# A change to a kernel

A Trainium2 kernel in Tile for eight cores. Each change is traced through the code before it is run; then its result is given, and at the end why.

## The inputs

From the reference program:

~~~python
kernel_name = 'mk_sandwich_d1_jaxref_r4_856e08'
~~~

The reference program's inputs, by name, type and shape, before any split over the cores:

~~~text
L0_attn_hidden_states: bfloat16 [4, 1024, 512]
L0_attn_W_in: bfloat16 [512, 2048]
L0_attn_b_in: bfloat16 [2048]
L0_attn_conv_w: bfloat16 [4, 1024]
L0_attn_conv_b: bfloat16 [1024]
L0_attn_W_x: bfloat16 [1024, 160]
L0_attn_W_dt: bfloat16 [128, 1024]
L0_attn_b_dt: bfloat16 [1024]
L0_attn_W_out: bfloat16 [1024, 512]
L0_attn_b_out: bfloat16 [512]
L0_attn_a_log: bfloat16 [1024, 16]
L0_attn_d_param: bfloat16 [1024]
L0_ffn_SU_ug: bfloat16 [512]
L0_ffn_SU_dp: bfloat16 [2048]
L0_ffn_Wscale_ug: bfloat16 [4096]
L0_ffn_Wscale_dp: bfloat16 [512]
L0_ffn_W_up: bfloat16 [2048, 512]
L0_ffn_W_gate: bfloat16 [2048, 512]
L0_ffn_W_down: bfloat16 [512, 2048]
~~~

## The kernel

This version passes the check below. Lines that stand in the diff are not repeated here, as marked.

~~~python
import numpy as np
import ml_dtypes
from concourse import mybir
import concourse.bass as bass
AF = mybir.ActivationFunctionType
ALU = mybir.AluOpType
BF = mybir.dt.bfloat16
F32 = mybir.dt.float32
G = [list(range(8))]
W8 = ("core_a", "core_b", "hbm")
EPS = 1e-5
def input_shard_spec():
    return {
        "L0_attn_conv_w": (None, W8),
        "L0_attn_conv_b": (W8,),
        "L0_attn_W_x": (W8, None),
        "L0_attn_W_dt": (None, W8),
        "L0_attn_b_dt": (W8,),
        "L0_attn_a_log": (W8, None),
        "L0_attn_d_param": (W8,),
        "L0_ffn_W_up": (W8, None),
        "L0_ffn_W_gate": (W8, None),
        "L0_ffn_W_down": (W8, None),
        "L0_ffn_Wscale_dp": (W8,),
    }
def _had(n):
    h = np.array([[1.0]], dtype=np.float32)
    while h.shape[0] < n:
        h = np.block([[h, h], [h, -h]])
    return h
def kernel(tc, ins, outs):
    nc = tc.nc
    out = outs[0]
    I = {k.split("_", 2)[2]: v for k, v in ins.items()}
    x = I["hidden_states"]
    consts = np.zeros((128, 320), dtype=np.float32)
    consts[:, 0:128] = np.eye(128)
    consts[:, 128:256] = _had(128)
    consts[np.arange(128), 256 + np.arange(128) % 64] = 1.0
    table = nc.inline_tensor(consts.astype(ml_dtypes.bfloat16), name="consts")
    H4 = _had(4)
    pid = nc.sync.partition_id()
    from contextlib import ExitStack
    with ExitStack() as es:
        cp = es.enter_context(tc.sbuf_pool(name="cp", bufs=1))
        wp = es.enter_context(tc.sbuf_pool(name="wp", bufs=2))
        psm = es.enter_context(tc.psum_pool(name="psm", bufs=2))
        psd = es.enter_context(tc.psum_pool(name="psd", bufs=2))
        psy = es.enter_context(tc.psum_pool(name="psy", bufs=1))
        dp = es.enter_context(tc.tile_pool(name="dp", bufs=2, space=bass.MemoryType.DRAM))
# ... lines 51 to 178 stand in the diff
            for r in range(8):
# ... lines 180 to 406 stand in the diff
~~~

## The check

Each version is built for the chip and then run in the instruction-level simulator with its race detector on. The run must end, and the outputs must be finite and agree with the reference within bounds. A version can fail by a data race, a semaphore race, a deadlock, NaN or inf, wrong values, a read of memory that it has not written, or a refusal by the build. The simulator fills memory that was never written with NaN and refuses most reads of bytes that still belong to an earlier tile. Tile gives a tile its slot at its first write; tiles of one tag take their slots in the order in which the code first writes them, while other ready work may be reordered; a deadlock over slots is found when the kernel is built.

## Change 1, to the kernel above

~~~diff
--- before.py
+++ after.py
@@ -51,128 +51,153 @@
         def misc(name, dt=F32, n=512):
             return psm.tile([128, n], dt, name=name, tag="misc")
         cst = cp.tile([128, 320], BF, name="cst")
-        nc.sync.dma_start(out=cst[:], in_=table[:])
+        nc.scalar.dma_start(out=cst[:], in_=table[:])
         ident, had, mask = cst[:, 0:128], cst[:, 128:256], cst[:, 256:320]
         xo = cp.tile([128, 4, 512], BF, name="xo")
-        for h in range(2):
-            nc.sync.dma_start(
-                out=xo[64 * h:64 * h + 64, :, :],
-                in_=x[:, bass.ds(pid * 64 + 512 * h, 64), :].rearrange("b q f -> q b f"),
-            )
-        wi = cp.tile([128, 4, 256], BF, name="wi")
-        for g in range(2):
-            nc.sync.dma_start(
-                out=wi[:, :, 128 * g:128 * g + 128],
-                in_=I["W_in"][:, bass.ds(pid * 128 + 1024 * g, 128)].rearrange("(c p) d -> p c d", p=128),
-            )
-        bi = cp.tile([128, 2], BF, name="bi")
-        for g in range(2):
-            nc.sync.dma_start(out=bi[:, g:g + 1], in_=I["b_in"][bass.ds(pid * 128 + 1024 * g, 128)].rearrange("(p o) -> p o", o=1))
+        for b0, b1 in ((0, 1), (1, 4)):
+            for h in range(2):
+                nc.sync.dma_start(
+                    out=xo[64 * h:64 * h + 64, b0:b1, :],
+                    in_=x[b0:b1, bass.ds(pid * 64 + 512 * h, 64), :].rearrange("b q f -> q b f"),
+                )
+            if b0 == 0:
+                wi = cp.tile([128, 4, 256], BF, name="wi")
+                bi = cp.tile([128, 2], BF, name="bi")
+                for g in range(2):
+                    nc.sync.dma_start(
+                        out=wi[:, :, 128 * g:128 * g + 128],
+                        in_=I["W_in"][:, bass.ds(pid * 128 + 1024 * g, 128)].rearrange("(c p) d -> p c d", p=128),
+                    )
+                for g in range(2):
+                    nc.sync.dma_start(out=bi[:, g:g + 1], in_=I["b_in"][bass.ds(pid * 128 + 1024 * g, 128)].rearrange("(p o) -> p o", o=1))
         vec = cp.tile([128, 7], BF, name="vec")
-        nc.sync.dma_start(out=vec[:, 0:4], in_=I["conv_w"][:, :].rearrange("k d -> d k"))
+        nc.scalar.dma_start(out=vec[:, 0:4], in_=I["conv_w"][:, :].rearrange("k d -> d k"))
         for j, k in enumerate(("conv_b", "b_dt", "d_param")):
-            nc.sync.dma_start(out=vec[:, 4 + j:5 + j], in_=I[k][:].rearrange("(p o) -> p o", o=1))
+            nc.scalar.dma_start(out=vec[:, 4 + j:5 + j], in_=I[k][:].rearrange("(p o) -> p o", o=1))
         wx = cp.tile([128, 160], BF, name="wx")
-        nc.sync.dma_start(out=wx[:], in_=I["W_x"][:, :])
+        nc.scalar.dma_start(out=wx[:], in_=I["W_x"][:, :])
         wdt = cp.tile([128, 128], BF, name="wdt")
         nc.sync.dma_start(out=wdt[:], in_=I["W_dt"][:, :])
         alog = cp.tile([128, 16], BF, name="alog")
         nc.sync.dma_start(out=alog[:], in_=I["a_log"][:, :])
         wo = cp.tile([128, 8, 512], BF, name="wo")
-        nc.sync.dma_start(out=wo[:], in_=I["W_out"][:, :].rearrange("(c p) f -> p c f", p=128))
         bo = cp.tile([1, 512], BF, name="bo")
-        nc.sync.dma_start(out=bo[:], in_=I["b_out"][:].rearrange("(o f) -> o f", o=1))
-        wu = wp.tile([128, 4, 512], BF, name="wu", tag="act", bufs=3)
-        for g, k in enumerate(("W_up", "W_gate")):
-            nc.sync.dma_start(out=wu[:, 2 * g:2 * g + 2, :], in_=I[k][:, :].rearrange("(i p) f -> p i f", p=128))
-        wdn = wp.tile([64, 2048], BF, name="wdn", tag="act", bufs=3)
-        nc.sync.dma_start(out=wdn[:], in_=I["W_down"][:, :])
+        wuwd = wp.tile([128, 4096], BF, name="wuwd", tag="og", bufs=1)
+        wu = wuwd[:, 0:2048].rearrange("p (i f) -> p i f", i=4)
+        wdn = wuwd[0:64, 2048:4096]
         fv = cp.tile([128, 38], BF, name="fv")
-        nc.sync.dma_start(out=fv[:, 0:4], in_=I["SU_ug"][:].rearrange("(c p) -> p c", p=128))
-        nc.sync.dma_start(out=fv[:, 4:20], in_=I["SU_dp"][:].rearrange("(c p) -> p c", p=128))
-        nc.sync.dma_start(out=fv[:, 20:36], in_=I["Wscale_ug"][0:2048].rearrange("(c p) -> p c", p=128))
-        nc.sync.dma_start(out=fv[:, 36:38], in_=I["Wscale_ug"][bass.ds(pid * 256 + 2048, 256)].rearrange("(c p) -> p c", p=128))
         wsd = cp.tile([64, 1], BF, name="wsd")
-        nc.sync.dma_start(out=wsd[:], in_=I["Wscale_dp"][:].rearrange("(p o) -> p o", o=1))
+        def late_loads_1():
+            for g, k in enumerate(("W_up", "W_gate")):
+                nc.sync.dma_start(out=wu[:, 2 * g:2 * g + 2, :], in_=I[k][:, :].rearrange("(i p) f -> p i f", p=128))
+            nc.sync.dma_start(out=fv[:, 36:38], in_=I["Wscale_ug"][bass.ds(pid * 256 + 2048, 256)].rearrange("(c p) -> p c", p=128))
+            nc.sync.dma_start(out=wdn, in_=I["W_down"][:, :])
+            nc.sync.dma_start(out=wsd[:], in_=I["Wscale_dp"][:].rearrange("(p o) -> p o", o=1))
+        def late_loads_2():
+            nc.sync.dma_start(out=fv[:, 0:4], in_=I["SU_ug"][:].rearrange("(c p) -> p c", p=128))
+            nc.sync.dma_start(out=fv[:, 4:20], in_=I["SU_dp"][:].rearrange("(c p) -> p c", p=128))
+            nc.sync.dma_start(out=fv[:, 20:36], in_=I["Wscale_ug"][0:2048].rearrange("(c p) -> p c", p=128))
+            nc.sync.dma_start(out=bo[:], in_=I["b_out"][:].rearrange("(o f) -> o f", o=1))
+            for j in range(4):
+                nc.sync.dma_start(out=wo[:, 2 * j:2 * j + 2, :], in_=I["W_out"][256 * j:256 * j + 256, :].rearrange("(c p) f -> p c f", p=128))
         nhalf = cp.tile([128, 4], F32, name="nhalf")
         nc.vector.memset(nhalf[:], -0.5)
         ones = cp.tile([1, 128], BF, name="ones")
         nc.vector.memset(ones[:], 1.0)
-        def layernorm_stats(src, tag):
-            st = wp.tile([128, 6], F32, name="st", tag=tag + "st")
-            mv = wp.tile([128, 2], F32, name="mv", tag=tag + "mv")
-            ve = wp.tile([128, 1], F32, name="ve", tag=tag + "ve")
-            rs = wp.tile([128, 1], F32, name="rs", tag=tag + "rs")
-            nc.vector.bn_stats(st[:], src)
-            nc.vector.bn_aggr(mv[:], st[:])
-            nc.vector.tensor_scalar(ve[:], mv[:, 1:2], EPS, None, ALU.add)
-            nc.gpsimd.tensor_tensor(rs[:], ve[:], nhalf[:, 0:1], ALU.pow)
-            return mv, rs
-        def ln1(b):
-            mv, rs = layernorm_stats(xo[:, b, :], "l1")
-            xn = wp.tile([128, 512], BF, name="xn", tag="xn", bufs=1)
-            nc.vector.tensor_scalar(xn[:], xo[:, b, :], mv[:, 0:1], rs[:, 0:1], ALU.subtract, ALU.mult)
-            return xn
-        vecf = cp.tile([128, 7], F32, name="vecf")
-        nc.vector.tensor_copy(vecf[:], vec[:])
-        diag = cp.tile([128, 5, 128], BF, name="diag")
-        for j in range(4):
-            nc.vector.tensor_scalar(diag[:, j, :], ident, vecf[:, j:j + 1], None, ALU.mult)
-        nc.vector.tensor_scalar(diag[:, 4, :], ident, vecf[:, 6:7], None, ALU.mult)
-        A = cp.tile([128, 16], F32, name="A")
         hid = [cp.tile([128, 1027], BF, name=f"hid{i}") for i in range(2)]
         for hh in hid:
             nc.vector.memset(hh[:, 0:3], 0.0)
+        pay = cp.tile([128, 256], BF, name="pay")
+        nc.vector.memset(pay[:, 128:256], 0.0)
+        vecf = cp.tile([128, 7], F32, name="vecf")
+        diag = cp.tile([128, 5, 128], BF, name="diag")
+        A = cp.tile([128, 16], F32, name="A")
+        mean1 = cp.tile([128, 4], F32, name="mean1")
+        nmean1 = cp.tile([128, 4], F32, name="nmean1")
+        rstd1 = cp.tile([128, 4], F32, name="rstd1")
         S = {}
-        def phase_a(b):
-            xn = ln1(b)
-            yield
+        W = {}
+        def small(name, n=1):
+            return wp.tile([128, n], F32, name=name, tag=name)
+        def ln1_stats(b0, b1):
+            v1 = small("v1", 4)
+            for b in range(b0, b1):
+                st = small("st", 6)
+                mv = small("mv", 2)
+                nc.vector.bn_stats(st[:], xo[:, b, :])
+                nc.vector.bn_aggr(mv[:], st[:])
+                nc.vector.tensor_copy(mean1[:, b:b + 1], mv[:, 0:1])
+                nc.vector.tensor_scalar(v1[:, b:b + 1], mv[:, 1:2], EPS, None, ALU.add)
+            nc.gpsimd.tensor_tensor(rstd1[:, b0:b1], v1[:, b0:b1], nhalf[:, b0:b1], ALU.pow)
+            nc.vector.tensor_scalar(nmean1[:, b0:b1], mean1[:, b0:b1], -1.0, None, ALU.mult)
+        def collective(key, outs_, sems=1):
+            c = tc.collective(replica_groups=G, shared_outs=[t[:] for t in outs_], sems=sems)
+            S[key] = (c, c.__enter__())
+            return S[key][1]
+        def close(key):
+            S.pop(key)[0].__exit__(None, None, None)
+        def a_norm(b):
+            xn = wp.tile([128, 512], BF, name="xn", tag="xn", bufs=1)
+            nc.vector.tensor_scalar(xn[:], xo[:, b, :], mean1[:, b:b + 1], rstd1[:, b:b + 1], ALU.subtract, ALU.mult)
             pt = psm.tile([128, 4, 128], BF, name="pt", tag="misc")
             for c in range(4):
                 nc.tensor.transpose(pt[:, c, :], xn[:, 128 * c:128 * c + 128], ident)
             xt = wp.tile([128, 4, 128], BF, name="xt", tag="xt", bufs=1)
             nc.scalar.copy(xt[:], pt[:])
-            xg = wp.tile([128, 8, 4, 128], BF, name="xg", tag="xg", bufs=1)
-            with tc.collective(replica_groups=G, shared_outs=[xg[:]], sems=1) as cc:
-                inc = cc.remote_dma_broadcast_einops(
-                    xg[:].rearrange("p r c q -> p r (c q)"), xt[:].rearrange("p c q -> p (c q)"),
-                    remote_sem=cc.sems[0], repeat="R p f -> S p R f")
-                cc.wait_inc(cc.sems[0], inc, acquire=[xg[:]])
-            yield
-            hd = hid[b % 2]
+            S["xt", b] = xt
+        def c1_ready(b):
+            S["xg", b] = wp.tile([128, 8, 4, 128], BF, name="xg", tag="xg", bufs=1)
+            collective("c1", [S["xg", b]])
+        def c1_go(b):
+            cc, xg = S["c1"][1], S["xg", b]
+            inc = cc.remote_dma_broadcast_einops(
+                xg[:].rearrange("p r c q -> p r (c q)"), S.pop(("xt", b))[:].rearrange("p c q -> p (c q)"),
+                remote_sem=cc.sems[0], repeat="R p f -> S p R f")
+            cc.wait_inc(cc.sems[0], inc, acquire=[xg[:]])
+            close("c1")
+        def a_hid(b):
+            hd, xg = hid[b % 2], S["xg", b]
             for h in range(2):
                 ph = misc("ph")
                 for c in range(4):
                     nc.tensor.matmul(ph[:].rearrange("p (r q) -> p r q", r=8), wi[:, c, 0:128],
                                      xg[:, :, c, 64 * h:64 * h + 64], start=c == 0, stop=c == 3)
                 nc.scalar.activation(hd[:, 3 + 512 * h:515 + 512 * h], ph[:], AF.Identity, bias=bi[:, 0:1])
-            yield
-            cv = wp.tile([128, 8, 2, 64], BF, name="cv", tag="cv")
-            sg = wp.tile([128, 1024], BF, name="sg", tag="sg")
+        def a_conv(b):
+            hd = hid[b % 2]
+            cv = S["cv", b] = wp.tile([128, 8, 2, 64], BF, name="cv", tag="cv")
             for h in range(2):
                 pc = misc("pc")
                 for k in range(4):
                     nc.tensor.matmul(pc[:], diag[:, k, :], hd[:, k + 512 * h:k + 512 * h + 512], start=k == 0, stop=k == 3)
                 nc.scalar.activation(cv[:, :, h, :], pc[:].rearrange("p (s q) -> p s q", s=8), AF.Silu, bias=vec[:, 4:5])
-            yield
-            xp = wp.tile([128, 8, 160], BF, name="xp", tag="xp", bufs=1)
-            cvr = cv[:].rearrange("p s h q -> p s (h q)")
+        def a_gate(b):
+            xg = S.pop(("xg", b))
+            sg = S["sg", b] = wp.tile([128, 1024], BF, name="sg", tag="sg")
+            for h in range(2):
+                pg = misc("pg")
+                for c in range(4):
+                    nc.tensor.matmul(pg[:].rearrange("p (r q) -> p r q", r=8), wi[:, c, 128:256],
+                                     xg[:, :, c, 64 * h:64 * h + 64], start=c == 0, stop=c == 3)
+                nc.scalar.activation(sg[:, 512 * h:512 * h + 512], pg[:], AF.Silu, bias=bi[:, 1:2])
+        def a_xp(b):
+            xp = S["xp", b] = wp.tile([128, 8, 160], BF, name="xp", tag="xp", bufs=1)
+            cvr = S["cv", b][:].rearrange("p s h q -> p s (h q)")
             for s0, s1 in ((0, 3), (3, 6), (6, 8)):
                 pp = misc("pp")
                 for s in range(s0, s1):
                     nc.tensor.matmul(pp[:, 160 * (s - s0):160 * (s - s0) + 160], cvr[:, s, :], wx[:], start=True, stop=True)
                 nc.scalar.copy(xp[:, s0:s1, :].rearrange("p s f -> p (s f)"), pp[:, 0:160 * (s1 - s0)])
-            xr = wp.tile([128, 8, 160], BF, name="xr", tag="xr", bufs=1)
-            with tc.collective(replica_groups=G, shared_outs=[xr[:]], sems=1) as cc:
-                inc = cc.remote_dma_broadcast_einops(xr[:], xp[:], remote_sem=cc.sems[0], rearrange="R p S f -> S p R f")
-                cc.wait_inc(cc.sems[0], inc, acquire=[xr[:]])
-            for h in range(2):
-                pg = misc("pg")
-                for c in range(4):
-                    nc.tensor.matmul(pg[:].rearrange("p (r q) -> p r q", r=8), wi[:, c, 128:256],
-                                     xg[:, :, c, 64 * h:64 * h + 64], start=c == 0, stop=c == 3)
-                nc.scalar.activation(sg[:, 512 * h:512 * h + 512], pg[:], AF.Silu, bias=bi[:, 1:2])
-            yield
+        def c2_ready(b):
+            S["xr", b] = wp.tile([128, 8, 160], BF, name="xr", tag="xr", bufs=1)
+            collective("c2", [S["xr", b]])
+        def c2_go(b):
+            cc, xr = S["c2"][1], S["xr", b]
+            inc = cc.remote_dma_broadcast_einops(xr[:], S.pop(("xp", b))[:], remote_sem=cc.sems[0], rearrange="R p S f -> S p R f")
+            cc.wait_inc(cc.sems[0], inc, acquire=[xr[:]])
+            close("c2")
+        def a_red(b):
+            xr = S.pop(("xr", b))
             pr = misc("pr")
             for r in range(8):
                 nc.tensor.matmul(pr[:, 0:128], xr[:, r, 0:128], ident, start=r == 0, stop=r == 7)
@@ -180,227 +205,391 @@
                 nc.tensor.matmul(pr[0:16, 128:256], xr[:, r, 144:160], ident, start=r == 0, stop=r == 7)
             for r in range(8):
                 nc.tensor.matmul(pr[:, 256:272], ident, xr[:, r, 128:144], start=r == 0, stop=r == 7)
-            pay = wp.tile([128, 256], BF, name="pay", tag="pay", bufs=1)
-            nc.vector.memset(pay[:, 128:256], 0.0)
             nc.scalar.copy(pay[:, 0:128], pr[:, 0:128])
             nc.scalar.copy(pay[0:16, 128:256], pr[0:16, 128:256])
-            bd = wp.tile([128, 16, 64], BF, name="bd", tag="bd", bufs=1)
+            bd = S["bd", b] = wp.tile([128, 16, 64], BF, name="bd", tag="bd", bufs=1)
             nc.vector.tensor_tensor(bd[:], pr[:, 256:272, None].to_broadcast([128, 16, 64]),
                                     mask[:, None, :].to_broadcast([128, 16, 64]), ALU.mult)
-            pyg = wp.tile([128, 8, 256], BF, name="pyg", tag="pyg", bufs=1)
-            bdg = [wp.tile([128, 8, 4, 64], BF, name="bdg", tag="bdg", bufs=5) for _ in range(4)]
-            with tc.collective(replica_groups=G, shared_outs=[pyg[:]] + [t[:] for t in bdg], sems=5) as cc:
-                i0 = cc.remote_dma_broadcast_einops(pyg[:], pay[:], remote_sem=cc.sems[0], repeat="R p f -> S p R f")
-                i1 = [cc.remote_dma_broadcast_einops(
-                    bdg[j][:].rearrange("p r n t -> p r (n t)"), bd[:, 4 * j:4 * j + 4, :].rearrange("p n t -> p (n t)"),
-                    remote_sem=cc.sems[1 + j], repeat="R p f -> S p R f") for j in range(4)]
-                cc.wait_inc(cc.sems[0], i0, acquire=[pyg[:]])
-                for j in range(4):
-                    cc.wait_inc(cc.sems[1 + j], i1[j], acquire=[bdg[j][:]])
-            cd = dp.tile([16, 1024], BF, name="cd", tag="cd")
+        def c3_ready(b):
+            S["pyg", b] = wp.tile([128, 8, 256], BF, name="pyg", tag="pyg", bufs=1)
+            S["bdg", b] = [wp.tile([128, 8, 4, 64], BF, name="bdg", tag="bdg", bufs=5) for _ in range(4)]
+            collective("c3", [S["pyg", b]] + S["bdg", b], sems=5)
+        def c3_go(b):
+            cc, pyg, bdg, bd = S["c3"][1], S["pyg", b], S["bdg", b], S.pop(("bd", b))
+            i0 = cc.remote_dma_broadcast_einops(pyg[:], pay[:], remote_sem=cc.sems[0], repeat="R p f -> S p R f")
+            i1 = [cc.remote_dma_broadcast_einops(
+                bdg[j][:].rearrange("p r n t -> p r (n t)"), bd[:, 4 * j:4 * j + 4, :].rearrange("p n t -> p (n t)"),
+                remote_sem=cc.sems[1 + j], repeat="R p f -> S p R f") for j in range(4)]
+            cc.wait_inc(cc.sems[0], i0, acquire=[pyg[:]])
+            for j in range(4):
+                cc.wait_inc(cc.sems[1 + j], i1[j], acquire=[bdg[j][:]])
+            close("c3")
+        def a_cd(b):
+            pyg = S["pyg", b]
+            cd = S["cd", b] = dp.tile([16, 1024], BF, name="cd", tag="cd")
             for h in range(2):
                 nc.sync.dma_start(
                     out=cd[:, 512 * h:512 * h + 512].rearrange("n (r q) -> n r q", r=8),
                     in_=pyg[0:16, :, 128 + 64 * h:192 + 64 * h])
-            cb = []
-            for j in range(8):
-                t = wp.tile([128, 2, 1024], BF, name="cb", tag="cb", bufs=6)
-                nc.sync.dma_start(
-                    out=t[:].rearrange("p n t -> p (n t)"),
-                    in_=cd[2 * j:2 * j + 2, :].rearrange("n t -> (n t)").rearrange("(o f) -> o f", o=1).to_broadcast([128, 2048]))
-                cb.append(t)
-            yield
-            dl = wp.tile([128, 1024], F32, name="dl", tag="dl")
+        def a_cb(b, j):
+            t = S["cb", b, j] = wp.tile([128, 2, 1024], BF, name="cb", tag="cb", bufs=5)
+            nc.sync.dma_start(
+                out=t[:].rearrange("p n t -> p (n t)"),
+                in_=S["cd", b][2 * j:2 * j + 2, :].rearrange("n t -> (n t)").rearrange("(o f) -> o f", o=1).to_broadcast([128, 2048]))
+        def a_delta(b):
+            pyg = S["pyg", b]
+            dl = S["dl", b] = wp.tile([128, 1024], F32, name="dl", tag="dl")
             for h in range(2):
                 pd = misc("pd")
                 nc.tensor.matmul(pd[:].rearrange("p (r q) -> p r q", r=8), wdt[:], pyg[:, :, 64 * h:64 * h + 64], start=True, stop=True)
                 nc.scalar.activation(dl[:, 512 * h:512 * h + 512], pd[:], AF.Softplus, bias=vec[:, 5:6])
-            dx = wp.tile([128, 8, 2, 64], BF, name="dx", tag="dx", bufs=1)
-            nc.vector.tensor_tensor(dx[:].rearrange("p r h q -> p h r q"), dl[:].rearrange("p (h r q) -> p h r q", h=2, r=8),
-                                    cv[:].rearrange("p r h q -> p h r q"), ALU.mult)
-            yield
+        def a_dx(b):
+            dx = S["dx", b] = wp.tile([128, 8, 2, 64], BF, name="dx", tag="dx", bufs=1)
+            nc.vector.tensor_tensor(dx[:].rearrange("p r h q -> p h r q"), S["dl", b][:].rearrange("p (h r q) -> p h r q", h=2, r=8),
+                                    S["cv", b][:].rearrange("p r h q -> p h r q"), ALU.mult)
+        def a_dxt(b):
             px = psm.tile([128, 8, 128], BF, name="px", tag="misc")
-            dxr = dx[:].rearrange("p r h q -> p r (h q)")
+            dxr = S.pop(("dx", b))[:].rearrange("p r h q -> p r (h q)")
             for r in range(8):
                 nc.tensor.transpose(px[:, r, :], dxr[:, r, :], ident)
-            dxt = wp.tile([128, 8, 128], BF, name="dxt", tag="dxt")
+            dxt = S["dxt", b] = wp.tile([128, 8, 128], BF, name="dxt", tag="dxt")
             nc.scalar.copy(dxt[:], px[:])
-            S[b] = (dl, dxt, bdg, cb, cv, sg)
-            yield
-        W = {}
-        def prep_ffn():
-            wos = wp.tile([128, 4, 2, 256], BF, name="wos", tag="act", bufs=3)
+        def p_up_scale():
             wsg = cp.tile([128, 2], F32, name="wsg")
             nc.vector.tensor_scalar(wsg[:], fv[:, 36:38], float(512 ** -0.5), None, ALU.mult)
             for i in range(2):
-                nc.gpsimd.tensor_scalar(wu[:, 2 + i, :], wu[:, 2 + i, :], wsg[:, i:i + 1], None, ALU.mult)
+                nc.vector.tensor_scalar(wu[:, 2 + i, :], wu[:, 2 + i, :], wsg[:, i:i + 1], None, ALU.mult)
+        def p_up_t():
+            wos = S["wos"] = wp.tile([128, 4, 2, 256], BF, name="wos", tag="act", bufs=2)
             for i in range(4):
                 pw = psm.tile([128, 4, 128], BF, name="pw", tag="misc")
                 for c in range(4):
                     nc.tensor.transpose(pw[:, c, :], wu[:, i, 128 * c:128 * c + 128], ident)
                 nc.scalar.copy(wos[:, :, i // 2, 128 * (i % 2):128 * (i % 2) + 128], pw[:])
-            yield
-            wug = cp.tile([128, 8, 4, 2, 256], BF, name="wug")
-            with tc.collective(replica_groups=G, shared_outs=[wug[:]], sems=1) as cc:
-                inc = cc.remote_dma_broadcast_einops(
-                    wug[:].rearrange("p r c g i -> p r (c g i)"), wos[:].rearrange("p c g i -> p (c g i)"),
-                    remote_sem=cc.sems[0], repeat="R p f -> S p R f")
-                cc.wait_inc(cc.sems[0], inc, acquire=[wug[:]])
-            yield
+        def c6_ready():
+            W["wug"] = cp.tile([128, 8, 4, 2, 256], BF, name="wug")
+            collective("c6", [W["wug"]])
+        def c6_go():
+            cc, wug = S["c6"][1], W["wug"]
+            inc = cc.remote_dma_broadcast_einops(
+                wug[:].rearrange("p r c g i -> p r (c g i)"), S.pop("wos")[:].rearrange("p c g i -> p (c g i)"),
+                remote_sem=cc.sems[0], repeat="R p f -> S p R f")
+            cc.wait_inc(cc.sems[0], inc, acquire=[wug[:]])
+            close("c6")
+        def p_dn_scale():
             wsf = cp.tile([64, 1], F32, name="wsf")
             nc.vector.tensor_copy(wsf[:], wsd[:])
-            nc.gpsimd.tensor_scalar(wdn[:], wdn[:], wsf[:, 0:1], None, ALU.mult)
+            nc.vector.tensor_scalar(wdn, wdn, wsf[:, 0:1], None, ALU.mult)
+        def p_dn_t():
             pw = psm.tile([128, 16, 64], BF, name="pw2", tag="misc")
             for c in range(16):
                 nc.tensor.transpose(pw[:, c, :], wdn[:, 128 * c:128 * c + 128], ident[0:64, 0:64])
-            b0 = wp.tile([128, 1024], F32, name="b0", tag="act", bufs=3)
-            b1 = wp.tile([128, 1024], F32, name="b1", tag="act", bufs=3)
+            b0 = S["b0"] = wp.tile([128, 1024], F32, name="b0", tag="act", bufs=2)
             nc.scalar.copy(b0[:], pw[:].rearrange("p c o -> p (c o)"))
-            bb = wp.tile([128, 1024], BF, name="bb", tag="fo")
+        def p_dn_fly(eng):
+            b0 = S.pop("b0")
+            b1 = wp.tile([128, 1024], F32, name="b1", tag="da", bufs=3)
+            bb = S["bb"] = wp.tile([128, 1024], BF, name="bb", tag="fo", bufs=1)
             src, dst = b0, b1
             for s in range(4):
                 hh = 64 << s
                 d = bb if s == 3 else dst
                 sv = src[:].rearrange("p (a two f) -> p a two f", two=2, f=hh)
                 dv = d[:].rearrange("p (a two f) -> p a two f", two=2, f=hh)
-                nc.gpsimd.tensor_tensor(dv[:, :, 0, :], sv[:, :, 0, :], sv[:, :, 1, :], ALU.add)
-                nc.gpsimd.tensor_tensor(dv[:, :, 1, :], sv[:, :, 0, :], sv[:, :, 1, :], ALU.subtract)
+                eng.tensor_tensor(dv[:, :, 0, :], sv[:, :, 0, :], sv[:, :, 1, :], ALU.add)
+                eng.tensor_tensor(dv[:, :, 1, :], sv[:, :, 0, :], sv[:, :, 1, :], ALU.subtract)
                 src, dst = d, src
-                yield
+        def p_dn_h():
             rsc = cp.tile([128, 16], F32, name="rsc")
             nc.vector.tensor_tensor(rsc[:], fv[:, 4:20], fv[:, 20:36], ALU.mult)
             nc.vector.tensor_scalar(rsc[:], rsc[:], float(2.0 ** -10), None, ALU.mult)
-            wdo = wp.tile([128, 16, 64], BF, name="wdo", tag="fo")
+            wdo = S["wdo"] = wp.tile([128, 16, 64], BF, name="wdo", tag="x1", bufs=1)
+            bb = S.pop("bb")
             for h in range(2):
                 ph = misc("phd")
                 nc.tensor.matmul(ph[:], had, bb[:, 512 * h:512 * h + 512], start=True, stop=True)
                 nc.vector.tensor_tensor(wdo[:, 8 * h:8 * h + 8, :], ph[:].rearrange("p (c o) -> p c o", c=8),
                                         rsc[:, 8 * h:8 * h + 8, None].to_broadcast([128, 8, 64]), ALU.mult)
-            wdg = cp.tile([128, 8, 16, 64], BF, name="wdg")
-            with tc.collective(replica_groups=G, shared_outs=[wdg[:]], sems=1) as cc:
-                inc = cc.remote_dma_broadcast_einops(
-                    wdg[:].rearrange("p r c o -> p r (c o)"), wdo[:].rearrange("p c o -> p (c o)"),
-                    remote_sem=cc.sems[0], repeat="R p f -> S p R f")
-                cc.wait_inc(cc.sems[0], inc, acquire=[wdg[:]])
-            yield
+        def c7_ready():
+            W["wdg"] = cp.tile([128, 8, 16, 64], BF, name="wdg")
+            collective("c7", [W["wdg"]])
+        def c7_go():
+            cc, wdg = S["c7"][1], W["wdg"]
+            inc = cc.remote_dma_broadcast_einops(
+                wdg[:].rearrange("p r c o -> p r (c o)"), S.pop("wdo")[:].rearrange("p c o -> p (c o)"),
+                remote_sem=cc.sems[0], repeat="R p f -> S p R f")
+            cc.wait_inc(cc.sems[0], inc, acquire=[wdg[:]])
+            close("c7")
+        def p_hsu():
             suf = cp.tile([128, 8], F32, name="suf")
             nc.vector.tensor_copy(suf[:, 0:4], fv[:, 0:4])
             nc.vector.tensor_scalar(suf[:, 4:8], fv[:, 0:4], -1.0, None, ALU.mult)
-            hsu = cp.tile([128, 8, 128], BF, name="hsu")
+            hsu = W["hsu"] = cp.tile([128, 8, 128], BF, name="hsu")
             for j in range(8):
-                nc.gpsimd.tensor_scalar(hsu[:, j, :], had, suf[:, j:j + 1], None, ALU.mult)
-            W.update(wug=wug, wdg=wdg, hsu=hsu)
-            yield
-        def phase_f(b):
-            yg = S.pop(("yg", b))
-            yr = wp.tile([128, 8, 128], BF, name="yr", tag="yr", bufs=1)
-            with tc.collective(replica_groups=G, shared_outs=[yr[:]], sems=1) as cc:
-                inc = cc.remote_dma_broadcast_einops(yr[:], yg[:], remote_sem=cc.sems[0], rearrange="R p S f -> S p R f")
-                cc.wait_inc(cc.sems[0], inc, acquire=[yr[:]])
-            yield
-            po = misc("po")
+                nc.vector.tensor_scalar(hsu[:, j, :], had, suf[:, j:j + 1], None, ALU.mult)
+        def p_wo():
+            ws = cp.tile([128, 8], F32, name="ws")
+            nc.vector.tensor_reduce(ws[:], wo[:], mybir.AxisListType.X, ALU.add)
+            nc.vector.tensor_scalar(ws[:], ws[:], 1.0 / 512, None, ALU.mult)
+            for r in range(8):
+                nc.vector.tensor_scalar(wo[:, r, :], wo[:, r, :], ws[:, r:r + 1], None, ALU.subtract)
+            bs = cp.tile([1, 1], F32, name="bs")
+            nc.vector.tensor_reduce(bs[:], bo[:], mybir.AxisListType.X, ALU.add)
+            nc.vector.tensor_scalar(bs[:], bs[:], 1.0 / 512, None, ALU.mult)
+            nc.vector.tensor_scalar(bo[:], bo[:], bs[:, 0:1], None, ALU.subtract)
+        def rstd_of(ss, tag):
+            ve = small(tag + "e")
+            rs = small(tag + "r")
+            nc.vector.tensor_scalar(ve[:], ss[:], 1.0 / 512, EPS, ALU.mult, ALU.add)
+            nc.gpsimd.tensor_tensor(rs[:], ve[:], nhalf[:, 0:1], ALU.pow)
+            return rs
+        def c4_ready(b):
+            S["yr", b] = wp.tile([128, 8, 128], BF, name="yr", tag="yr", bufs=1)
+            collective("c4", [S["yr", b]])
+        def c4_go(b):
+            cc, yr = S["c4"][1], S["yr", b]
+            inc = cc.remote_dma_broadcast_einops(yr[:], S.pop(("yg", b))[:], remote_sem=cc.sems[0], rearrange="R p S f -> S p R f")
+            cc.wait_inc(cc.sems[0], inc, acquire=[yr[:]])
+            close("c4")
+        def f_out(b):
+            yr = S.pop(("yr", b))
+            po = S["po", b] = misc("po")
             nc.tensor.matmul(po[:], ones[:], bo[:], start=True, stop=False)
             for r in range(8):
                 nc.tensor.matmul(po[:], yr[:, r, :], wo[:, r, :], start=False, stop=r == 7)
-            mv, rs = layernorm_stats(po[:], "l2")
-            x1 = wp.tile([128, 512], F32, name="x1", tag="x1", bufs=1)
-            nc.vector.tensor_scalar(x1[:], po[:], mv[:, 0:1], rs[:, 0:1], ALU.subtract, ALU.mult)
-            nc.vector.tensor_tensor(x1[:], x1[:], xo[:, b, :], ALU.add)
-            yield
-            mv, rs = layernorm_stats(x1[:], "l3")
+            jk = wp.tile([128, 512], BF, name="jk", tag="sf")
+            ss = small("ss2")
+            nc.scalar.activation(jk[:], po[:], AF.Square, accum_out=ss[:])
+            S["rs2", b] = rstd_of(ss, "l2")
+        def f_x1(b):
+            x1 = S["x1", b] = wp.tile([128, 512], F32, name="x1", tag="x1", bufs=1)
+            nc.vector.scalar_tensor_tensor(x1[:], S.pop(("po", b))[:], S.pop(("rs2", b))[:, 0:1], xo[:, b, :], ALU.mult, ALU.add)
+            jk = wp.tile([128, 512], BF, name="jk", tag="sf")
+            ss = small("ss3")
+            nc.scalar.activation(jk[:], x1[:], AF.Square, bias=nmean1[:, b:b + 1], accum_out=ss[:])
+            S["rs3", b] = rstd_of(ss, "l3")
+        def f_xm(b):
             xm = wp.tile([128, 512], BF, name="xm", tag="xm", bufs=1)
-            nc.vector.tensor_scalar(xm[:], x1[:], mv[:, 0:1], rs[:, 0:1], ALU.subtract, ALU.mult)
+            nc.vector.tensor_scalar(xm[:], S["x1", b][:], mean1[:, b:b + 1], S.pop(("rs3", b))[:, 0:1], ALU.subtract, ALU.mult)
             pt = psm.tile([128, 4, 128], BF, name="pt2", tag="misc")
             for c in range(4):
                 nc.tensor.transpose(pt[:, c, :], xm[:, 128 * c:128 * c + 128], ident)
-            xt = wp.tile([128, 4, 128], BF, name="xt2", tag="xt2", bufs=1)
+            xt = S["xt2", b] = wp.tile([128, 4, 128], BF, name="xt2", tag="xt2", bufs=1)
             nc.scalar.copy(xt[:], pt[:])
+        def f_had(b):
+            xt = S.pop(("xt2", b))
             ph = misc("phx")
             for k in range(4):
                 for c in range(4):
                     nc.tensor.matmul(ph[:, 128 * k:128 * k + 128], W["hsu"][:, c + (0 if H4[k, c] > 0 else 4), :],
                                      xt[:, c, :], start=c == 0, stop=c == 3)
-            hx = wp.tile([128, 4, 128], BF, name="hx", tag="hx", bufs=1)
+            hx = S["hx", b] = wp.tile([128, 4, 128], BF, name="hx", tag="hx", bufs=1)
             nc.scalar.copy(hx[:], ph[:].rearrange("p (k q) -> p k q", k=4))
-            yield
-            act = wp.tile([128, 16, 128], BF, name="act", tag="act", bufs=3)
-            for grp in range(4):
-                pgu = []
-                for g in (1, 0):
-                    pq = misc("pq")
-                    for j in range(4):
-                        ch = 4 * grp + j
-                        for c in range(4):
-                            nc.tensor.matmul(pq[:, 128 * j:128 * j + 128],
-                                             W["wug"][:, ch // 2, c, g, 128 * (ch % 2):128 * (ch % 2) + 128],
-                                             hx[:, c, :], start=c == 0, stop=c == 3)
-                    pgu.append(pq)
-                sf = wp.tile([128, 512], BF, name="sf", tag="sf")
-                nc.scalar.activation(sf[:], pgu[0][:], AF.Silu)
-                nc.vector.tensor_tensor(act[:, 4 * grp:4 * grp + 4, :].rearrange("p c q -> p (c q)"), pgu[1][:], sf[:], ALU.mult)
-                yield
-            pf = misc("pf")
+            S["act", b] = wp.tile([128, 16, 128], BF, name="act", tag="act", bufs=2)
+        def f_gu(b, grp):
+            hx, act = S["hx", b], S["act", b]
+            pgu = []
+            for g in (1, 0):
+                pq = misc("pq")
+                for j in range(4):
+                    ch = 4 * grp + j
+                    for c in range(4):
+                        nc.tensor.matmul(pq[:, 128 * j:128 * j + 128],
+                                         W["wug"][:, ch // 2, c, g, 128 * (ch % 2):128 * (ch % 2) + 128],
+                                         hx[:, c, :], start=c == 0, stop=c == 3)
+                pgu.append(pq)
+            sf = wp.tile([128, 512], BF, name="sf", tag="sf")
+            nc.scalar.activation(sf[:], pgu[0][:], AF.Silu)
+            nc.vector.tensor_tensor(act[:, 4 * grp:4 * grp + 4, :].rearrange("p c q -> p (c q)"), pgu[1][:], sf[:], ALU.mult)
+        def f_down(b):
+            act = S.pop(("act", b))
+            pf = S["pf", b] = misc("pf")
             for c in range(16):
                 nc.tensor.matmul(pf[:].rearrange("p (r o) -> p r o", r=8), act[:, c, :], W["wdg"][:, :, c, :], start=c == 0, stop=c == 15)
-            mv, rs = layernorm_stats(pf[:], "l4")
-            fo = wp.tile([128, 512], F32, name="fo", tag="fo")
-            nc.vector.tensor_scalar(fo[:], pf[:], mv[:, 0:1], rs[:, 0:1], ALU.subtract, ALU.mult)
-            ob = wp.tile([128, 512], BF, name="ob", tag="ob", bufs=1)
-            nc.vector.tensor_tensor(ob[:], fo[:], x1[:], ALU.add)
-            yield
-            og = wp.tile([128, 8, 512], BF, name="og", tag="xg", bufs=1)
-            with tc.collective(replica_groups=G, shared_outs=[og[:]], sems=1) as cc:
-                inc = cc.remote_dma_broadcast_einops(og[:], ob[:], remote_sem=cc.sems[0], repeat="R p f -> S p R f")
-                cc.wait_inc(cc.sems[0], inc, acquire=[og[:]])
+            st = small("st", 6)
+            mv = S["mv4", b] = small("mv", 2)
+            nc.vector.bn_stats(st[:], pf[:])
+            nc.vector.bn_aggr(mv[:], st[:])
+            ve = small("l4e")
+            rs = S["rs4", b] = small("l4r")
+            nc.vector.tensor_scalar(ve[:], mv[:, 1:2], EPS, None, ALU.add)
+            nc.gpsimd.tensor_tensor(rs[:], ve[:], nhalf[:, 0:1], ALU.pow)
+        def f_ob(b):
+            mv, rs = S.pop(("mv4", b)), S.pop(("rs4", b))
+            fo = wp.tile([128, 512], F32, name="fo", tag="fo", bufs=1)
+            nc.vector.tensor_scalar(fo[:], S.pop(("pf", b))[:], mv[:, 0:1], rs[:, 0:1], ALU.subtract, ALU.mult)
+            ob = S["ob", b] = wp.tile([128, 512], BF, name="ob", tag="ob", bufs=1)
+            nc.vector.tensor_tensor(ob[:], fo[:], S.pop(("x1", b))[:], ALU.add)
+        def c5_ready(b):
+            S["og", b] = wp.tile([128, 8, 512], BF, name="og", tag="og", bufs=1)
+            collective("c5", [S["og", b]])
+        def c5_go(b):
+            cc, og = S["c5"][1], S["og", b]
+            inc = cc.remote_dma_broadcast_einops(og[:], S.pop(("ob", b))[:], remote_sem=cc.sems[0], repeat="R p f -> S p R f")
+            cc.wait_inc(cc.sems[0], inc, acquire=[og[:]])
+            close("c5")
+        def f_store(b):
+            og = S.pop(("og", b))
             for h in range(2):
                 nc.sync.dma_start(
                     out=out[b, 512 * h:512 * h + 512, :].rearrange("(r q) f -> q r f", r=8),
                     in_=og[64 * h:64 * h + 64, :, :])
-            yield
-        def phase_s(b, side):
-            dl, dxt, bdg, cb, cv, sg = S.pop(b)
-            ya = psy.tile([128, 1024], F32, name="ya", tag="ya")
-            for h in range(2):
-                nc.tensor.matmul(ya[:, 512 * h:512 * h + 512].rearrange("p (s q) -> p s q", s=8), diag[:, 4, :], cv[:, :, h, :], start=True, stop=False)
-            for n in range(16):
-                da = wp.tile([128, 1024], F32, name="da", tag="da", bufs=2)
-                nc.scalar.activation(da[:], dl[:], AF.Exp, scale=A[:, n:n + 1])
-                pb = psd.tile([128, 1024], F32, name="pb", tag="pb")
-                for r in range(8):
-                    for h in range(2):
-                        nc.tensor.matmul(pb[:, 512 * h + 64 * r:512 * h + 64 * r + 64],
-                                         dxt[64 * h:64 * h + 64, r, :], bdg[n // 4][64 * h:64 * h + 64, r, n % 4, :], start=True, stop=True)
-                hs = wp.tile([128, 1024], BF, name="hs", tag="hs", bufs=3)
-                nc.vector.tensor_tensor_scan(hs[:], da[:], pb[:], 0.0, ALU.mult, ALU.add)
-                hc = wp.tile([128, 1024], BF, name="hc", tag="hc", bufs=2)
-                nc.gpsimd.tensor_tensor(hc[:], hs[:], cb[n // 2][:, n % 2, :], ALU.mult)
+        def s_exp(g):
+            b, n = divmod(g, 16)
+            da = S["da", g] = wp.tile([128, 1024], F32, name="da", tag="da", bufs=3)
+            nc.scalar.activation(da[:], S["dl", b][:], AF.Exp, scale=A[:, n:n + 1])
+        def s_dbx(g):
+            b, n = divmod(g, 16)
+            pb = S["pb", g] = psd.tile([128, 1024], F32, name="pb", tag="pb")
+            dxt, bdg = S["dxt", b], S["bdg", b]
+            for r in range(8):
                 for h in range(2):
-                    nc.tensor.matmul(ya[:, 512 * h:512 * h + 512], ident, hc[:, 512 * h:512 * h + 512], start=False, stop=n == 15)
-                for _ in range(side[1]):
-                    next(side[0], None)
-            yg = wp.tile([128, 8, 128], BF, name="yg", tag="yg", bufs=1)
+                    nc.tensor.matmul(pb[:, 512 * h + 64 * r:512 * h + 64 * r + 64],
+                                     dxt[64 * h:64 * h + 64, r, :], bdg[n // 4][64 * h:64 * h + 64, r, n % 4, :], start=True, stop=True)
+        def s_scan(g):
+            hs = S["hs", g] = wp.tile([128, 1024], BF, name="hs", tag="hs", bufs=2)
+            nc.vector.tensor_tensor_scan(hs[:], S.pop(("da", g))[:], S.pop(("pb", g))[:], 0.0, ALU.mult, ALU.add)
+        def s_hc(g, eng):
+            b, n = divmod(g, 16)
+            hc = S["hc", g] = wp.tile([128, 1024], BF, name="hc", tag="hc", bufs=2)
+            eng.tensor_tensor(hc[:], S.pop(("hs", g))[:], S["cb", b, n // 2][:, n % 2, :], ALU.mult)
+        def s_sum(g):
+            b, n = divmod(g, 16)
+            if n == 0:
+                ya = S["ya"] = psy.tile([128, 1024], F32, name="ya", tag="ya")
+                for h in range(2):
+                    nc.tensor.matmul(ya[:, 512 * h:512 * h + 512].rearrange("p (s q) -> p s q", s=8), diag[:, 4, :],
+                                     S["cv", b][:, :, h, :], start=True, stop=False)
+            hc = S.pop(("hc", g))
+            for h in range(2):
+                nc.tensor.matmul(S["ya"][:, 512 * h:512 * h + 512], ident, hc[:, 512 * h:512 * h + 512], start=False, stop=n == 15)
+        def s_yg(b):
+            yg = S["yg", b] = wp.tile([128, 8, 128], BF, name="yg", tag="yg", bufs=1)
             nc.vector.tensor_tensor(yg[:].rearrange("p s (h q) -> p h s q", h=2),
-                                    ya[:].rearrange("p (h s q) -> p h s q", h=2, s=8),
-                                    sg[:].rearrange("p (h s q) -> p h s q", h=2, s=8), ALU.mult)
-            S[("yg", b)] = yg
-        def chain(*gs):
-            for g in gs:
-                yield from g
-        def drain(g):
-            for _ in g:
-                pass
-        drain(phase_a(0))
-        nc.scalar.activation(A[:], alog[:], AF.Exp)
-        nc.vector.tensor_scalar(A[:], A[:], -1.0, None, ALU.mult)
-        for b in range(4):
-            gs = []
-            if b < 3:
-                gs.append(phase_a(b + 1))
-            if b == 0:
-                gs.append(prep_ffn())
-            else:
-                gs.append(phase_f(b - 1))
-            g = chain(*gs)
-            phase_s(b, (g, 2 if b == 0 else 1))
-            drain(g)
-        drain(phase_f(3))
+                                    S.pop("ya")[:].rearrange("p (h s q) -> p h s q", h=2, s=8),
+                                    S["sg", b][:].rearrange("p (h s q) -> p h s q", h=2, s=8), ALU.mult)
+        ET = mybir.EngineType
+        with tc.manual_schedule(engines={ET.PE, ET.Activation, ET.DVE, ET.Pool, ET.SP}):
+            late_loads_1()
+            ln1_stats(0, 1)
+            a_norm(0)
+            c1_ready(0)
+            nc.scalar.activation(A[:], alog[:], AF.Exp)
+            c1_go(0)
+            nc.vector.tensor_copy(vecf[:], vec[:])
+            for j in range(5):
+                nc.vector.tensor_scalar(diag[:, j, :], ident, vecf[:, (0, 1, 2, 3, 6)[j]:(1, 2, 3, 4, 7)[j]], None, ALU.mult)
+            nc.vector.tensor_scalar(A[:], A[:], -1.0, None, ALU.mult)
+            ln1_stats(1, 4)
+            p_up_scale()
+            p_dn_scale()
+            a_hid(0)
+            c2_ready(0)
+            a_conv(0)
+            a_xp(0)
+            c2_go(0)
+            late_loads_2()
+            a_gate(0)
+            p_dn_t()
+            p_dn_fly(nc.vector)
+            c3_ready(0)
+            a_red(0)
+            c3_go(0)
+            a_norm(1)
+            p_up_t()
+            a_cd(0)
+            a_delta(0)
+            a_dx(0)
+            a_dxt(0)
+            for j in range(5):
+                a_cb(0, j)
+            s_exp(0)
+            s_exp(1)
+            s_dbx(0)
+            c1_ready(1)
+            c1_go(1)
+            p_dn_h()
+            p_hsu()
+            side = {}
+            def at(g, f, *a):
+                side.setdefault(g, []).append((f, a))
+            at(1, p_wo)
+            for b in range(4):
+                o = 16 * b
+                for j in (5, 6, 7):
+                    at(o + 2 * j - 8, a_cb, b, j)
+                if b < 3:
+                    at(o + 0, a_hid, b + 1)
+                    at(o + 1, a_conv, b + 1)
+                    at(o + 2, a_gate, b + 1)
+                    at(o + 3, a_xp, b + 1)
+                    at(o + 3, c2_ready, b + 1)
+                    at(o + 4, c2_go, b + 1)
+                    at(o + 6, a_red, b + 1)
+                    at(o + 6, c3_ready, b + 1)
+                    at(o + 7, c3_go, b + 1)
+                    at(o + 9, a_cd, b + 1)
+                    at(o + 10, a_delta, b + 1)
+                    at(o + 11, a_dx, b + 1)
+                    at(o + 12, a_dxt, b + 1)
+                    for j in range(5):
+                        at(o + (10, 11, 12, 14, 16)[j], a_cb, b + 1, j)
+                    if b < 2:
+                        at(o + 8, a_norm, b + 2)
+                        at(o + 9, c1_ready, b + 2)
+                        at(o + 10, c1_go, b + 2)
+                if b == 0:
+                    at(o + 11, c6_ready)
+                    at(o + 12, c6_go)
+                    at(o + 14, c7_ready)
+                    at(o + 15, c7_go)
+                if b < 3:
+                    f = o + 16
+                    at(f + 1, s_yg, b)
+                    at(f + 1, c4_ready, b)
+                    at(f + 2, c4_go, b)
+                    at(f + 4, f_out, b)
+                    at(f + 5, f_x1, b)
+                    at(f + 6, f_xm, b)
+                    at(f + 7, f_had, b)
+                    at(f + 9, f_gu, b, 0)
+                    at(f + 10, f_gu, b, 1)
+                    at(f + 11, f_gu, b, 2)
+                    at(f + 12, f_gu, b, 3)
+                    at(f + 13, f_down, b)
+                    at(f + 14, f_ob, b)
+                    at(f + 14, c5_ready, b)
+                    at(f + 15, c5_go, b)
+                    at(f + 17, f_store, b)
+            def run(g):
+                for f, a in side.pop(g, []):
+                    f(*a)
+            for g in range(64):
+                if g + 2 < 64:
+                    s_exp(g + 2)
+                if g + 1 < 64:
+                    s_dbx(g + 1)
+                s_scan(g)
+                s_hc(g, nc.vector if g == 63 else nc.gpsimd)
+                if g > 0 and g % 16 != 1:
+                    s_sum(g - 1)
+                run(g)
+                if g % 16 == 1:
+                    s_sum(g - 1)
+            s_sum(63)
+            for g in sorted(side):
+                run(g)
+            c4_ready(3)
+            s_yg(3)
+            c4_go(3)
+            f_out(3)
+            f_x1(3)
+            f_xm(3)
+            f_had(3)
+            for grp in range(4):
+                f_gu(3, grp)
+            c5_ready(3)
+            f_down(3)
+            f_ob(3)
+            c5_go(3)
+            f_store(3)
~~~

### Trace

1. The hunks, in order.
   - Loads of `cst`, `vec`, `wx` move to the scalar queue. `xo` is loaded as batch 0, then batches 1 to 3. `wu` and `wdn` become views of `wuwd` (tag `og`). `fv`, `wsd`, `bo`, `wo` go into `late_loads_1/2`.
   - LN1 statistics become `mean1`, `nmean1`, `rstd1`. `pay` becomes permanent.
   - `phase_a` is split into steps, and each collective into ready and go. `cb` goes from 6 to 5 buffers.
   - FFN prep retags: `b0`, `wos` and `act` share `act` (2), `b1` shares `da` (3), `bb` shares `fo` (1), `wdo` shares `x1` (1).
   - `p_wo` centres `wo` and `bo`. LN2 and LN3 use Square with `accum_out`.
   - The scan is split into `s_*`; `hs` goes from 3 to 2. Everything runs in `tc.manual_schedule` over five engines, with a table `side`.

2. Space in `cp`, padded to 32 bytes. cst 640, xo 4096, wi 2048, bi 32, vec 32, wx 320, wdt 256, alog 32, wo 8192, bo 1024, fv 96, wsd 32, nhalf 32, ones 256, hid 4160, pay 512, vecf 32, diag 1280, A 64, three LN1 vectors 96, wsg 32, wug 32768, wsf 32, rsc 64, wdg 16384, suf 32, hsu 2048, ws 32, bs 32. Sum 74656.

3. Space in `wp`. og 8192, xg 8192, xn 1024, xt 1024, cv 4096, sg 4096, xp 2560, xr 2560, bd 2048, pyg 4096, bdg 20480, cb 20480, dl 8192, dx 2048, dxt 4096, act 8192, da 12288, fo 2048, x1 2048, sf 2048, xm 1024, xt2 1024, hx 1024, yg 2048, yr 2048, ob 1024, hs 4096, hc 4096. Sum 136192. Eleven small tags of two 32-byte slots add 704. Total 211552 against about 208 KiB, the usable size the Trainium skill's SBUF page gives. It fits, by about 1,200 bytes.

4. PSUM: `misc` takes 2 banks, `pb` 2 x 2, `ya` 2. That is 8 of 8.

5. Does a shared tag block? `act`: `b0` is written in `p_dn_t` and last read in `p_dn_fly`; `wos` is last read by `c6_go` at g=12; `act(0)` is first written at g=25 in `f_gu`. `da`: b1, da0, da1, and da2 takes b1's slot after the butterfly, which is earlier on the vector queue. `fo`: `bb` ends in `p_dn_h`, `fo` starts at g=30. `x1`: `wdo` ends at `c7_go`, g=15; x1(0) starts at g=21. `og`: `wuwd` ends in `p_up_t`, and og(0) starts at g=30. Each closes.

6. Does `misc` (2) hang? `po` is held from f+4 to `f_x1` at f+5, and f+5 begins with `f_x1`. `pf` is held from f+13 to `f_ob` at f+14, with no other `misc` write between. `f_gu` uses exactly two, both consumed inside it.

7. Main loop. g=0: exp(2), dbx(1), scan(0), hc(0). g=1: hc(1), then side, then `s_sum(0)`. g=2: scan(2) needs hs(0), read by hc(0); hc(2) needs hc(0), read by `s_sum(0)`, already issued. g=17: `s_sum(15)` went at g=16, `s_yg(0)` reads `ya` in `run(17)`, then `s_sum(16)` writes the next `ya`. The `g % 16 == 1` branch places that. g=63: hc on the vector engine, then `s_sum(63)`, side entries 64 and 65 through `sorted(side)`, then `s_yg(3)`.

8. `cb` with 5 slots: cb5 at o+2 follows hc(o+1), the last reader of cb0; cb6 at o+4, cb7 at o+6. Next batch's j=0 at o+10 reuses cb3's slot (n=6,7), j=1 at o+11 cb4's (8,9), j=2 at o+12 cb5's (10,11), j=3 at o+14 cb6's, j=4 at o+16 cb7's. Every last reader is issued before the reuse.

9. `bdg` with 5 slots, 4 tiles per batch. The next batch's four tiles take the spare slot and those of bdg(b,0), (b,1), (b,2). bdg(b,2) is read by dbx for n=8..11, the last issued at g=o+10, but `c3_ready(b+1)` stands at o+6. Does an engine block there? Pool would be fatal: hc(o+7) stands behind it, `s_sum(o+7)` waits for that, and dbx(o+11) stands behind it on PE. On SP it would not be: cb5 to cb7 are issued by o+6, before `c3_ready` in the list, and the next SP work is only batch b+1's. `a_delta(b+1)` at o+10 follows dbx(o+11) on PE, so PE does not wait on `pyg` before freeing the slot. Which queue carries the ready signal and the remote DMA is not printed. The placement is consistent with SP, and this remains an open risk rather than a finding.

10. Other reused tiles: sg(b+1) at o+2 takes sg(b-1), read by `s_yg(b-1)` at o+1. cv(b+1) at o+1 takes cv(b-1), last read at g=16(b-1)+1. dl and dxt are reused a batch later. xg(b+2) at o+9 follows `a_gate(b+1)` at o+2. `pyg` is free after `a_delta(b)`. Collectives never overlap: o+3/4, 6/7, 9/10, 11/12, 14/15, f+1/2, f+14/15, where f+1 and f+2 fall before the next o+3.

11. Are all bytes written before reading? `pay[:, 128:256]` is zeroed once, and later batches rewrite only rows 0:16. `wdn` is rows 0:64 of `wuwd`, all loaded, and only those are read. `wo` and `bo` load in `late_loads_2`, before `p_wo` at g=1. `nmean1` for all batches comes from the two `ln1_stats` calls.

12. Values. Centring `wo` over f and `bo` makes `po` zero-mean, so sum of squares / 512 is its variance. x1 = po*rs2 + xo then keeps xo's mean, so `nmean1` as bias in Square and `mean1` in `f_xm` are right. bf16 rounding of the centred weights leaves a tiny residue. `accum_out`, `ws` and `bs` are F32. `scalar_tensor_tensor` has one PSUM input, legal under the PSUM page. No Pool instruction touches PSUM.

13. Weighing: space, slot order, first writes and algebra close. The riskiest access is `c3_ready(b+1)` claiming bdg(b,2)'s slot at o+6; `at(o + 2 * j - 8, a_cb, b, j)`, which puts cb7 before it, and dbx(o+11) ahead of `a_delta` close it if the collective's waits are not on Pool. The forecast is a pass, with deadlock as the chief alternative.

Verdict before the run: it passes the check (chance of passing: 66 in 100).

### Result

The version deadlocked.

~~~text
concourse.bass_interp.DeadlockException: Deadlock detected!
Tile bdg_769 (needed by I-770, InstRemoteDMABroadcastHostgenTriggerAnt from kernel.py::135) is waiting for a slot of tag 'bdg' (without tag= or offset=, a tile's tag is its name) of pool 'wp' (bufs=5); all of that tag's slots are held by bdg_323, bdg_324, bdg_766, bdg_767, bdg_768.
Tile hs_860 (needed by I-861, InstTensorScalarPtr from kernel.py::451) is waiting for a slot of tag 'hs' (without tag= or offset=, a tile's tag is its name) of pool 'wp' (bufs=2); all of that tag's slots are held by hs_791, hs_826.
If the tiles on a line above must be live at the same time, raise bufs= for their tag or give some of them another tag.
Core 0, ins I-771, InstRegisterAlu from kernel.py::135 deadlocked waiting for instruction I-770, InstRemoteDMABroadcastHostgenTriggerAnt from kernel.py::135 to start in instruction I-771
Core 0, ins I-794, InstTensorTensor from kernel.py::455 deadlocked waiting for instruction I-771, InstRegisterAlu from kernel.py::135 to start in instruction I-794
Core 0, ins I-797, InstRemoteDMABroadcastHostgenTriggerAnt from kernel.py::219 deadlocked waiting for instruction I-770, InstRemoteDMABroadcastHostgenTriggerAnt from kernel.py::135 to complete in instruction I-797
Core 0, ins I-797, InstRemoteDMABroadcastHostgenTriggerAnt from kernel.py::219 deadlocked waiting for instruction I-794, InstTensorTensor from kernel.py::455 to start in instruction I-797
Core 0, ins I-797, InstRemoteDMABroadcastHostgenTriggerAnt from kernel.py::219 deadlocked waiting for instruction I-771, InstRegisterAlu from kernel.py::135 to start in instruction I-797
Core 0, ins I-798, InstRemoteDMABroadcastHostgenTriggerAnt from kernel.py::220 deadlocked waiting for instruction I-770, InstRemoteDMABroadcastHostgenTriggerAnt from kernel.py::135 to complete in instruction I-798
[cut]
~~~

## Trying a fix

Step 9's open risk, Pool branch: `c3_ready(1)` waits there for `bdg_769`, needing `bdg_323`'s slot; `hc` (I-794) and `hs_860` follow. A sixth slot needs only `bdg(b,1)` freed, by dbx(o+7) at g=o+6; its 4096 bytes must come from shared tags.

~~~diff
--- before.py
+++ after.py
@@ -213,5 +213,5 @@
         def c3_ready(b):
             S["pyg", b] = wp.tile([128, 8, 256], BF, name="pyg", tag="pyg", bufs=1)
-            S["bdg", b] = [wp.tile([128, 8, 4, 64], BF, name="bdg", tag="bdg", bufs=5) for _ in range(4)]
+            S["bdg", b] = [wp.tile([128, 8, 4, 64], BF, name="bdg", tag="bdg", bufs=6) for _ in range(4)]
             collective("c3", [S["pyg", b]] + S["bdg", b], sems=5)
         def c3_go(b):
@@ -245,5 +245,5 @@
                 nc.scalar.activation(dl[:, 512 * h:512 * h + 512], pd[:], AF.Softplus, bias=vec[:, 5:6])
         def a_dx(b):
-            dx = S["dx", b] = wp.tile([128, 8, 2, 64], BF, name="dx", tag="dx", bufs=1)
+            dx = S["dx", b] = wp.tile([128, 8, 2, 64], BF, name="dx", tag="bd", bufs=1)
             nc.vector.tensor_tensor(dx[:].rearrange("p r h q -> p h r q"), S["dl", b][:].rearrange("p (h r q) -> p h r q", h=2, r=8),
                                     S["cv", b][:].rearrange("p r h q -> p h r q"), ALU.mult)
@@ -370,10 +370,10 @@
             S["rs3", b] = rstd_of(ss, "l3")
         def f_xm(b):
-            xm = wp.tile([128, 512], BF, name="xm", tag="xm", bufs=1)
+            xm = wp.tile([128, 512], BF, name="xm", tag="xn", bufs=1)
             nc.vector.tensor_scalar(xm[:], S["x1", b][:], mean1[:, b:b + 1], S.pop(("rs3", b))[:, 0:1], ALU.subtract, ALU.mult)
             pt = psm.tile([128, 4, 128], BF, name="pt2", tag="misc")
             for c in range(4):
                 nc.tensor.transpose(pt[:, c, :], xm[:, 128 * c:128 * c + 128], ident)
-            xt = S["xt2", b] = wp.tile([128, 4, 128], BF, name="xt2", tag="xt2", bufs=1)
+            xt = S["xt2", b] = wp.tile([128, 4, 128], BF, name="xt2", tag="xt", bufs=1)
             nc.scalar.copy(xt[:], pt[:])
         def f_had(b):
~~~

At g=o+6 two slots are spare and the other two come from `bdg(b,0)` and `bdg(b,1)`, whose last reader dbx(o+7) is already issued. Sharing `bd` with `dx`, `xn` with `xm` and `xt` with `xt2` frees 2048 + 1024 + 1024 bytes, so the total stays 211552. Each shared tile is read or sent before the next one is written. The remaining risk is a race or a second deadlock that this one hid. Chance of passing: 80 in 100.

The patched version passed the check.

The run confirms that the sixth slot, for which the three retags pay the space, clears the build's deadlock and that the check finds no second fault behind it; the patched version was not run on a chip. It cures the fault. It gives up some overlap: `dx` now waits for the sends of `bd`, and `xm` and `xt2` take turns with `xn` and `xt`. Moving `c3_ready` to o+10, with the steps after it, is another place to mend, untested. Those steps could not all move by four: `s_exp` reads `dl` of the next batch at g=o+14 and `s_dbx` reads its `dxt` at g=o+15, so `a_delta` must stand at o+13 or earlier and `a_dxt` at o+14 or earlier.

## Why change 1 failed

A tile waits for the last reader or writer of its slot's earlier tile, and in a fixed order that instruction must not depend on work queued behind the wait. That a tile takes its slot at its first write is the check's; that the ready signal holds the Pool queue comes from the message. The kernel before the change also had `bufs=5`, but no `manual_schedule`; the freedom to reorder ready work likely protected it.

On a chip. The build stops while the instructions are being ordered, so no program exists and nothing reaches a chip.

The trace in hindsight. Step 9 found the exact cycle, "Pool would be fatal", and then leaned away from it on "The placement is consistent with SP", while still calling it "an open risk". That leaning had no support: `cb7` preceding `c3_ready` on SP shows that SP would survive, not that SP carries the signal. Step 13 counted slot order as closed and made the pass depend on the condition "if the collective's waits are not on Pool". What held Pool was the ready signal waiting for a slot; a `wait_inc` by default executes nothing and holds no engine.

Two smaller slips are harmless: step 7 names a side entry 64, but the only entry left after g=63 is 65 (`f_store` of batch 2), and step 1 says that everything runs in `manual_schedule`, while the first loads and the memsets stand before it.

The slot arithmetic in step 9 is right. The printed code showed that `ET.Pool` is among the engines of `manual_schedule` and that hc runs on `nc.gpsimd` for every g but 63. A wait placed at o+6, four steps ahead of the issue of its release at o+10, deserved the heavier weight, with the ready signal's queue alone left to settle. The space total, 211552 bytes, recounts correctly, and the patched version keeps it unchanged.

To carry over. When a hand-ordered schedule splits a collective into ready and go, check that every slot the ready step needs has its last reader or writer issued earlier, or that this instruction depends on no work queued behind the ready signal. In such a schedule, with Pool among its engines, the ready signal occupies the Pool queue while it waits for the slot, and stalls the Pool work behind it.
